# A change to a kernel

A Trainium2 kernel in raw Bass. Each change is traced through the code before it is run; then its result is given, and at the end why.

## The inputs

From the reference program:

~~~python
kernel_name = 'mk_conv_preact_d2_conv_nhwc1024_r4_2fc4df'
~~~

The reference program's inputs, by name, type and shape:

~~~text
x: float32 [4, 16, 16, 256]
L0_conv_w_in: float32 [8, 16]
L0_conv_w_qk: float32 [256, 128]
L0_conv_w_out: float32 [16, 8]
L0_conv_rel_bias: float32 [32, 8]
L1_conv_w_qkv: float32 [768, 256]
L1_conv_w_out: float32 [256, 256]
~~~

## The kernel

This version passes the check below. Parts that the changes do not touch are left out, as marked.

~~~python
import math
from contextlib import ExitStack
import numpy as np
import concourse.bass as bass
from concourse import mybir
F32 = mybir.dt.float32
F32R = mybir.dt.float32r
ALU = mybir.AluOpType
ACT = mybir.ActivationFunctionType
AX = mybir.AxisListType
P = 128
BATCH, HEIGHT, WIDTH, CH = 4, 16, 16, 256
TOK = HEIGHT * WIDTH
TT = TOK // P
CT = CH // P
HD = 16
HA = 8
HB = 16
CHUNK = 4 * WIDTH
NCH = TOK // CHUNK
GRP = 32
GC = CH // GRP
EPS = 1e-5
SCALE = HD ** -0.5
LOWEST = float(np.finfo(np.float32).min)
NBUCKET = 32
MAXDIST = 32
UNITS = 2 * BATCH
BLK = 8
BW = 512
TOEP = CH + P
NDIAG = 512
C_ID, C_GRP, C_SUB, C_HEAD, C_QUAD, C_HALF, C_PAIR, C_LOW = (0, P, 2 * P) + tuple(2 * P + HD + n for n in (0, 8, 12, 14, 18))
C_END = C_LOW + 1
# ... lines 35 to 46 left out
    half, exact = NBUCKET // 2, NBUCKET // 4
# ... lines 48 to 52 left out
def build(nc, x, w_in, w_qk, w_outa, rel_bias, w_qkv, w_outb, consts, buckets, out):
    with ExitStack() as ctx:
        def sb(name, shape, dt=F32):
            return ctx.enter_context(nc.sbuf_tensor(name, shape, dt))
        def sem(name):
            return ctx.enter_context(nc.semaphore(name))
        X = sb("X", [P, BATCH, TT, CH])
# ... lines 60 to 65 left out
        Rs = sb("Rs", [P, BATCH, GRP])
        eps = sb("eps", [P, 1])
        warm = sb("warm", [P, 2])
        avg = sb("avg", [P, P])
        con = sb("con", [P, C_END])
        minus = sb("minus", [P, P], F32R)
        rb = sb("rb", [NBUCKET, HA])
        Km = sb("Km", [P, 2, 4, TOK], F32R)
        Tk = sb("Tk", [P, HA, TOEP])
        Tq = sb("Tq", [P, HA, TOEP])
        win = sb("win", [HA, HEIGHT])
        wouta = sb("wouta", [HEIGHT, HA])
        WinK = sb("WinK", [P, TT, P])
        WoutK = sb("WoutK", [P, TT, P])
        WQh, WQl, WKh, WKl = (sb(n, [P, 2, P], F32R) for n in ("WQh", "WQl", "WKh", "WKl"))
        WTh = sb("WTh", [P, CT, 3 * CH], F32R)
        WTl = sb("WTl", [P, CT, 3 * CH], F32R)
        WoT = sb("WoT", [P, 2, CH])
        XRh = sb("XRh", [P, CH], F32R)
        XRl = sb("XRl", [P, CH], F32R)
        QH = sb("QH", [P, 2, CH], F32R)
        QF = sb("QF", [P, 2, CH])
        KF = sb("KF", [P, 2, CH])
        Qst = sb("Qst", [P, 2, 2, CH], F32R)
        MRING = 11
        QM = sb("QM", [P, MRING, CH], F32R)
        KH = sb("KH", [P, 2, 2, CH], F32R)
        KL = sb("KL", [P, 2, 2, CH], F32R)
        VA = sb("VA", [P, 3, 2, HA, 32])
        XT = sb("XT", [P, CT, TOK])
        XTh = sb("XTh", [P, CT, TOK], F32R)
        XTl = sb("XTl", [P, CT, TOK], F32R)
        bst = sb("bst", [P, CT, 6])
        agg = sb("agg", [P, CT, 2])
        gm = sb("gm", [P, CT])
# ... lines 101 to 106 left out
        KORDER = (0, 0, 1, 2, 3, 2, 1)
        WINDOW = (0, 1, 5, 3)
# ... lines 109 to 111 left out
        QRING = 3
        Qk = sb("Qk", [P, QRING, BW])
        VB = sb("VB", [P, 2, NCH, HB, 32])
        PT = sb("PT", [P, BLK, BW])
# ... lines 116 to 122 left out
        NM = sb("NM", [P, 2, 32])
        DRING = 3
        D = sb("D", [P, DRING, BW], F32R)
        OS = sb("OS", [P, 2, BW])
        RC = sb("RC", [P, 2, 16])
        ON = sb("ON", [P, 2, 2, P])
        OT = sb("OT", [P, 2, 2, P])
        Y = sb("Y", [P, 2, CH])
        bank = [ctx.enter_context(nc.psum_tensor(f"bank{n}", [P, BW], F32)) for n in range(8)]
        S_BANK, Z_BANK, O_BANK, F_BANK, G_BANK = 0, 2, 4, 6, 7
        rows = nc.dram_tensor("bias_rows", (HA, NDIAG), F32, kind="Internal").ap()
# ... lines 134 to 137 left out
        TPARTS = 4
        toep_in = [sem(f"toep_in{n}") for n in range(TPARTS)]
        y_out = [sem(f"y_out{half}") for half in range(2)]
        fills, dve_fills = sem("fills"), sem("dve_fills")
        rounded = sem("rounded")
        spread_ready = sem("spread_ready")
        small_done, small_ready = sem("small_done"), sem("small_ready")
        diag_done, diag_ready = sem("diag_done"), sem("diag_ready")
        wqk_done, wqk_ready = sem("wqk_done"), sem("wqk_ready")
        wb_done, wb_ready, wl_ready = sem("wb_done"), sem("wb_ready"), sem("wl_ready")
        tq_done, tq_ready = sem("tq_done"), sem("tq_ready")
        part_ready, mean_done, mu_ready = sem("part_ready"), sem("mean_done"), sem("mu_ready")
        cent_ready, cent_pool, sq_ready = sem("cent_ready"), sem("cent_pool"), sem("sq_ready")
        part2_ready, var_done, sd_ready, rs_ready = sem("part2_ready"), sem("var_done"), sem("sd_ready"), sem("rs_ready")
        xn_dve, xn_pool = sem("xn_dve"), sem("xn_pool")
        xr_done, xr_ready, xrl_ready = sem("xr_done"), sem("xr_ready"), sem("xrl_ready")
        q_done, k_done, v_done = sem("q_done"), sem("k_done"), sem("v_done")
        qh_ready, kh_ready, q_ready, k_ready, v_ready = (sem(n) for n in ("qh_ready", "kh_ready", "q_ready", "k_ready", "v_ready"))
        vx_ready = sem("vx_ready")
        xt_done, gm_done, gv_done, xt_ready, xf_ready, xl_ready = (sem(n) for n in ("xt_done", "gm_done", "gv_done", "xt_ready", "xf_ready", "xl_ready"))
        agg_ready, mom_ready, gve_ready, grs_ready, gnb_ready = (sem(n) for n in ("agg_ready", "mom_ready", "gve_ready", "grs_ready", "gnb_ready"))
        stat_step = sem("stat_step")
        s_done, max_ready, da_ready, d_ready = (sem(n) for n in ("s_done", "max_ready", "da_ready", "d_ready"))
        km_ready, qk_ready = sem("km_ready"), sem("qk_ready")
        zb_ready, qm_ready = sem("zb_ready"), sem("qm_ready")
        z_done, p_ready, pv_done, os_ready = sem("z_done"), sem("p_ready"), sem("pv_done"), sem("os_ready")
        t1_done, rc_ready, on_ready, t2_done, ot_ready, f_done = (sem(n) for n in ("t1_done", "rc_ready", "on_ready", "t2_done", "ot_ready", "f_done"))
        res_ready = sem("res_ready")
        block = ctx.enter_context(nc.Block())
        def is_a(i):
            return i < BATCH
        def halves(i):
            return i + 1 if is_a(i) else BATCH + 2 * (i - BATCH + 1)
        def grouped(t, b):
            return t[:, b].rearrange("p t (g c) -> p t g c", c=GC)
        def spread(t, b):
            return t[:, b].unsqueeze(1).unsqueeze(3).to_broadcast([P, TT, GRP, GC])
        def v_total(i):
            return i + 1 if is_a(i) else BATCH + 2 * (i - BATCH + 1)
        LAG = 4
        STEPS = UNITS * BLK + 12
        IN_A, IN_B = range(BATCH), range(BATCH, UNITS)
        XR_A, Q_A, K_A, V_A = -8, -6, -4, -2
        XT_B, GM_B, GV_B, Q_B, K_B, V_B = -9, -8, -7, -4, -3, -2
        FINISH = [(range(UNITS - 1), (10, 13), (12, 15), (13, 16), (15, 18)),
                  (range(UNITS - 1, UNITS), (10, 13), (12, 15), (13, 16), (14, 17))]
        def units_a(units):
            return [i for i in units if i in IN_A]
        def units_b(units):
            return [i for i in units if i in IN_B]
        def due(t, when, units):
            i, rest = divmod(t - when, BLK)
            return [i] if rest == 0 and i in units else []
        AHEAD = 2
        GROUPS = [(0, 1), (1, 2), (2, BATCH)]
        SUM_BANK = [O_BANK + 1, O_BANK, O_BANK + 1]
        @block.sync
        def _(sp):
# ... lines 196 to 198 left out
            for b in range(1, BATCH):
                sp.dma_start(X[:, b], x[b].rearrange("(t p) c -> p t c", p=P)).then_inc(x_in[b], 16)
            sp.wait_ge(diag_ready, 1)
            sp.dma_start(rows, diag).then_inc(rows_out, 16)
            sp.wait_ge(rows_out, 16)
            for n in range(TPARTS):
                h0, h1 = n * HA // TPARTS, (n + 1) * HA // TPARTS
                sp.dma_start(Tk[:, h0:h1, :], bass.AP(rows.tensor, h0 * NDIAG, [[1, P], [NDIAG, h1 - h0], [1, TOEP]])).then_inc(toep_in[n], 16)
            sp.dma_start(wqkv, w_qkv.rearrange("(a p) c -> p a c", p=P)).then_inc(wqkv_in, 16)
            sp.dma_start(woutb, w_outb.rearrange("(a p) c -> p a c", p=P)).then_inc(woutb_in, 16)
# ... lines 209 to 216 left out
        def _(pool):
            pool.wait_ge(win_in, 16)
            nc.gpsimd.tensor_copy(wins, win[:].unsqueeze(2).to_broadcast([HA, HEIGHT, WIDTH])).then_inc(spread_ready, 1)
            pool.wait_ge(wouta_in, 16)
            nc.gpsimd.tensor_copy(woutas, wouta[:].unsqueeze(2).to_broadcast([HEIGHT, HA, HD])).then_inc(spread_ready, 1)
            nc.gpsimd.memset(VA[:, :, :, :, HD:], 1.0).then_inc(fills, 1)
            nc.gpsimd.memset(mhalf[:], -0.5).then_inc(fills, 1)
            for n in range(2):
                pool.wait_ge(fills, 2 + 3 * n)
                nc.gpsimd.memset(VB[:, n, 1:, :, HD:], 1.0).then_inc(fills, 1)
                pool.wait_ge(fills, 3 + 3 * n)
                nc.gpsimd.memset(VB[0:CHUNK, n, 0, :, HD:], 1.0).then_inc(fills, 1)
                pool.wait_ge(fills, 4 + 3 * n)
                nc.gpsimd.memset(VB[CHUNK:, n, 0], 0.0).then_inc(fills, 1)
            pool.wait_ge(fills, 8)
            def center(g):
                pool.wait_ge(mu_ready, g)
                for b in range(*GROUPS[g]):
                    nc.gpsimd.tensor_tensor(grouped(Xc, b), grouped(X, b), spread(Mu, b), op=ALU.subtract).then_inc(cent_pool, 1)
            def scale(g, b):
                pool.wait_ge(rs_ready, g + 1)
                nc.gpsimd.tensor_tensor(grouped(Xn, b)[:, :, ::-1, ::-1], grouped(Xc, b), spread(Rs, b), op=ALU.mult).then_inc(xn_pool, 1)
            def diagonal(i, u):
                idx = i * BLK + u
                pool.wait_ge(max_ready, idx + 1)
                if idx >= DRING:
                    pool.wait_ge(z_done, idx - DRING + 1)
                nc.gpsimd.tensor_tensor(D[:, idx % DRING, 0:CH].rearrange("p (h q) -> p h q", h=2),
                                        con[:, C_ID:C_ID + P].unsqueeze(1).to_broadcast([P, 2, P]),
                                        NM[:, i % 2, 2 * u:2 * u + 2].unsqueeze(2).to_broadcast([P, 2, P]), op=ALU.mult).then_inc(da_ready, 1)
            def high_and_low(i):
                pool.wait_ge(qh_ready, i + 1)
                if i >= 2:
                    pool.wait_ge(qm_ready, BLK * (i - 1))
                nc.gpsimd.tensor_tensor(Qst[:, i % 2], QF[:], QH[:].bitcast(F32), op=ALU.add).then_inc(q_ready, 1)
            def low_keys(i):
                pool.wait_ge(kh_ready, i + 1)
                nc.gpsimd.tensor_tensor(KL[:, i % 2], KF[:], KH[:, i % 2].bitcast(F32), op=ALU.subtract).then_inc(k_ready, 1)
            def head_queries(i, u):
                b, idx = i - BATCH, (i - BATCH) * BLK + u
                c, g = u // 2, u % 2
                if u == 0:
                    pool.wait_ge(qh_ready, i + 1)
                if idx >= QRING:
                    pool.wait_ge(z_done, i * BLK + u - QRING + 1)
                nc.gpsimd.tensor_tensor(
                    Qk[:, idx % QRING, :].rearrange("p (a v q) -> p v a q", a=4, v=2),
                    Qn[:, b % 2, g, c * CHUNK:(c + 1) * CHUNK].unsqueeze(1).unsqueeze(1).to_broadcast([P, 2, 4, CHUNK]),
                    con[:, C_HEAD:C_HEAD + 8].rearrange("p (v a) -> p v a", v=2).unsqueeze(3).to_broadcast([P, 2, 4, CHUNK]),
                    op=ALU.mult).then_inc(qk_ready, 1)
            def scale_b(b):
                if b:
                    pool.wait_ge(xf_ready, b)
                pool.wait_ge(gve_ready, b + 1)
                nc.gpsimd.tensor_tensor(grs[:], gve[:], mhalf[:], op=ALU.pow).then_inc(grs_ready, 1)
            def window_values(b, ahead):
                n = b % 2
                pool.wait_ge(v_ready, v_total(BATCH + b))
                pool.wait_ge(grs_ready, b + 1)
                if ahead < BATCH * BLK:
                    pool.wait_ge(da_ready, ahead + 1)
                else:
                    pool.wait_ge(qk_ready, ahead - BATCH * BLK + 1)
                nc.gpsimd.tensor_copy(VB[0:CHUNK, n, 0, :, 0:HD], VB[0:CHUNK, n, 1, :, 0:HD]).then_inc(vx_ready, 1)
                pool.wait_ge(vx_ready, 3 * b + 1)
                nc.gpsimd.tensor_copy(VB[0:CHUNK, n, 2, :, 0:HD], VB[0:CHUNK, n, 3, :, 0:HD]).then_inc(vx_ready, 1)
                pool.wait_ge(vx_ready, 3 * b + 2)
                nc.gpsimd.tensor_copy(VB[CHUNK:, n, 2, :, 0:HD], VB[CHUNK:, n, 1, :, 0:HD]).then_inc(vx_ready, 1)
                pool.wait_ge(vx_ready, 3 * b + 3)
            center(1)
            center(2)
# ... lines 288 to 305 left out
        def _(pe):
            ident = con[:, C_ID:C_ID + P]
            def small_weights():
                pe.wait_ge(con_in, 16)
                pe.wait_ge(spread_ready, 2)
                small = bank[Z_BANK]
                for t in range(TT):
                    lhs = wins[:, t * 8:(t + 1) * 8, :].rearrange("h c f -> h (c f)")
                    nc.tensor.matmul(small[:, t * HA:(t + 1) * HA], lhs, con[0:HA, C_ID:C_ID + HA], start=True, stop=True)
                lhs = woutas.rearrange("c h f -> c (h f)")
                nc.tensor.matmul(small[:, 64:64 + HEIGHT], lhs, con[0:HEIGHT, C_ID:C_ID + HEIGHT], start=True, stop=True).then_inc(small_done, 1)
            def bias_rows():
                pe.wait_ge(rb_in, 16)
                pe.wait_ge(hot_in, 16)
                nc.tensor.matmul(bank[Z_BANK + 1][0:HA, :], rb[:], hot, start=True, stop=True).then_inc(diag_done, 1)
            def query_key_weights():
                pe.wait_ge(con_in, 16)
                pe.wait_ge(wqk_in, 16)
                for a in range(2):
                    last = nc.tensor.transpose(bank[S_BANK][:, a * P:(a + 1) * P], wqk[:, a, :], ident)
                last.then_inc(wqk_done, 1)
            def query_bias(h):
                if h == 0:
                    pe.wait_ge(small_ready, 2)
                    pe.wait_ge(diag_ready, 1)
                pe.wait_ge(toep_in[h * TPARTS // HA], 16)
                if h >= 2:
                    pe.wait_ge(tq_ready, h - 1)
                for w in range(3):
                    last = nc.tensor.transpose(bank[Z_BANK + h % 2][:, w * P:(w + 1) * P], Tk[:, h, w * P:(w + 1) * P], ident)
                last.then_inc(tq_done, 1)
            def moments(g, which, ready, done):
                b0, b1 = GROUPS[g]
                pe.wait_ge(ready, g + 1)
                if g == 2:
                    pe.wait_ge(rs_ready, 1)
                col = 256 * which
                for t in range(TT):
                    last = nc.tensor.matmul(bank[SUM_BANK[g]][:, col:col + (b1 - b0) * GRP], avg[:],
                                            Part[:, which, b0:b1, t, :], start=(t == 0), stop=(t == TT - 1))
                last.then_inc(done, 1)
            def wait_bank_f(i):
                if i > 0:
                    if is_a(i - 1):
                        pe.wait_ge(k_ready if i == 1 else kh_ready, i)
                    else:
                        pe.wait_ge(kh_ready, i)
            def project_a(i, step):
                f = bank[G_BANK if step % 2 else F_BANK]
                if step == 0:
                    if i == 0:
                        pe.wait_ge(xn_dve, 1)
                        pe.wait_ge(small_ready, 2)
                    else:
                        pe.wait_ge(xn_pool, i)
                    wait_bank_f(i)
                    for t in range(TT):
                        last = nc.tensor.matmul(f[:, 0:CH], WinK[:, t, :], Xn[:, i, t, :], start=(t == 0), stop=(t == TT - 1))
                    last.then_inc(xr_done, 1)
                if step == 1:
                    if i == 0:
                        pe.wait_ge(wqk_ready, 4)
                    else:
                        pe.wait_ge(v_ready, v_total(i - 1))
                    pe.wait_ge(xr_ready, i + 1)
                    for n, (w, v) in enumerate(((WQh, XRh), (WQl, XRh), (WQh, XRl))):
                        if v is XRl:
                            pe.wait_ge(xrl_ready, i + 1)
                        for t in range(2):
                            last = nc.tensor.matmul(f[:, t * CH:(t + 1) * CH], w[:, t, :], v[:, ::-1],
                                                    start=(n + t == 0), stop=(n == 2), skip_group_check=True)
                    last.then_inc(q_done, 1)
                if step == 2:
                    for n, (w, v) in enumerate(((WKh, XRh), (WKl, XRh), (WKh, XRl))):
                        for t in range(2):
                            last = nc.tensor.matmul(f[:, t * CH:(t + 1) * CH], w[:, t, :], v[:],
                                                    start=(n + t == 0), stop=(n == 2), skip_group_check=True)
                    last.then_inc(k_done, 1)
                if step == 3:
                    pe.wait_ge(qh_ready if i else q_ready, i + 1)
                    for m in range(2):
                        for t in range(TT):
                            last = nc.tensor.matmul(f[:, m * P:(m + 1) * P], Xn[:, i, t, m * P:(m + 1) * P], WinK[:, t, :],
                                                    start=(t == 0), stop=(t == TT - 1))
                    last.then_inc(v_done, 1)
            def project_b(i, step):
# ... lines 392 to 401 left out
                if step == 1:
                    pe.wait_ge(agg_ready, b + 1)
                    pe.wait_ge(v_ready, v_total(i - 1))
                    nc.tensor.matmul(m[:, 0:CT], con[:, C_GRP:C_GRP + P], agg[:, :, 0], start=True, stop=True).then_inc(gm_done, 1)
                if step == 2:
                    pe.wait_ge(mom_ready, b + 1)
                    nc.tensor.matmul(m[:, 4:4 + CT], con[:, C_GRP:C_GRP + P], mom[:], start=True, stop=True).then_inc(gv_done, 1)
                if step in (3, 4):
                    if step == 3:
# ... lines 411 to 416 left out
                    for n, (w, v) in enumerate(((WTh, XTh), (WTl, XTh), (WTh, XTl))):
                        if step == 3 and v is XTl:
                            pe.wait_ge(xl_ready, b + 1)
                        for g in range(2):
                            for k in range(CT):
                                col = (step - 3) * CH + g * P
                                last = nc.tensor.matmul(f[:, g * TOK:(g + 1) * TOK], w[:, k, col:col + P], v[:, k, :],
                                                        start=(n + g + k == 0), stop=(n == 2 and k == CT - 1), skip_group_check=True)
                    last.then_inc(q_done if step == 3 else k_done, 1)
                if step == 5:
                    f = m
                    pe.wait_ge(qh_ready, i + 1)
                    for n, (w, v) in enumerate(((WTh, XTh), (WTl, XTh), (WTh, XTl))):
                        for t in range(TT):
                            for k in range(CT):
                                last = nc.tensor.matmul(f[:, t * CH:(t + 1) * CH], v[:, k, t * P:(t + 1) * P], w[:, k, 2 * CH:],
                                                        start=(n + t + k == 0), stop=(n == 2 and k == CT - 1), skip_group_check=True)
                    last.then_inc(v_done, 1)
            def scores_a(i, u):
                s = bank[S_BANK + u % 2]
                queries = QM[:, (i * BLK + u) % MRING, :]
                pe.wait_ge(qm_ready, i * BLK + u + 1)
                for nt in range(2):
                    last = nc.tensor.matmul(s[:, nt * CH:(nt + 1) * CH], queries[:, nt * P:(nt + 1) * P], KH[:, i % 2, u // 4, :], start=(nt == 0), stop=(nt == 1), skip_group_check=True)
                return last
            def scores_b(i, u):
                b = i - BATCH
                c, g = u // 2, u % 2
                if u < 2:
                    pe.wait_ge(km_ready, 2 * b + g + 1)
                keys = Km[:, g, :, :]
                if c == 0:
                    rhs = keys[:, :, 0:CHUNK].unsqueeze(2).to_broadcast([P, 4, 2, CHUNK])
                else:
                    rhs = keys[:, :, (c - 1) * CHUNK:(c + 1) * CHUNK]
                return nc.tensor.matmul(bank[S_BANK + u % 2][:], Qs[:, b % 2, g, c].rearrange("p v q -> p (v q)"), rhs,
                                        start=True, stop=True)
            def shifted_a(i, u):
                z = bank[Z_BANK + u % 2]
                n, q = i % 2, u // 4
                zs = z[:].rearrange("p (s n) -> p s n", s=2)
                nc.tensor.matmul(z[:], minus[:], D[:, (i * BLK + u) % DRING, 0:CH].unsqueeze(1).to_broadcast([P, 2, CH]),
                                 start=True, stop=False, skip_group_check=True)
                for s in range(2):
                    for keys in (KH, KL):
                        last = nc.tensor.matmul(zs[:, s, :], keys[:, n, q, s * P:(s + 1) * P], QM[:, (i * BLK + u) % MRING, :],
                                                start=False, stop=(s == 1 and keys is KL), skip_group_check=True)
                return last
            def shifted_b(i, u):
                z = bank[Z_BANK + u % 2]
                b = i - BATCH
                c, g = u // 2, u % 2
                nc.tensor.matmul(z[:], minus[:], D[:, (i * BLK + u) % DRING, :], start=True, stop=False, skip_group_check=True)
                pe.wait_ge(qk_ready, b * BLK + u + 1)
                w = WINDOW[c] * CHUNK
                return nc.tensor.matmul(z[:], Kf[:, b % 3, g, w:w + 2 * CHUNK], Qk[:, (b * BLK + u) % QRING, :],
                                        start=False, stop=True, skip_group_check=True)
            def scores(i, u):
                idx = i * BLK + u
                if u == 0:
                    pe.wait_ge(q_ready, i + 1)
                    if is_a(i):
                        pe.wait_ge(kh_ready, i + 1)
                if idx >= 2:
                    pe.wait_ge(max_ready, idx - 1)
                (scores_a if is_a(i) else scores_b)(i, u).then_inc(s_done, 1)
            def shifted(i, u):
                idx = i * BLK + u
                if is_a(i):
                    pe.wait_ge(da_ready, idx + 1)
                else:
                    pe.wait_ge(d_ready, idx - BATCH * BLK + 1)
                if u == 0:
                    pe.wait_ge(k_ready if is_a(i) else kh_ready, i + 1)
                if idx >= 2:
                    pe.wait_ge(p_ready, idx - 1)
                (shifted_a if is_a(i) else shifted_b)(i, u).then_inc(z_done, 1)
            def values(i, half):
                o = bank[O_BANK + half]
# ... lines 496 to 560 left out
            def weights_b(n):
                if n == 0:
                    pe.wait_ge(wqkv_in, 16)
                    pe.wait_ge(rs_ready, 2)
                else:
                    pe.wait_ge(wl_ready, n)
                if n == 3:
                    pe.wait_ge(woutb_in, 16)
                for m in range(4):
                    if n < 3:
                        src = wqkv[:, 2 * n + m % 2, (m // 2) * P:(m // 2 + 1) * P]
                    else:
                        src = woutb[:, m % 2, (m // 2) * P:(m // 2 + 1) * P]
                    last = nc.tensor.transpose(bank[O_BANK][:, m * P:(m + 1) * P], src, ident)
                last.then_inc(wb_done, 1)
            pe.wait_ge(dve_fills, 1)
            moments(0, 0, part_ready, mean_done)
            bias_rows()
            query_key_weights()
            moments(0, 1, part2_ready, var_done)
            small_weights()
            moments(1, 0, part_ready, mean_done)
            project_a(0, 0)
            moments(2, 0, part_ready, mean_done)
            project_a(0, 1)
            project_a(0, 2)
            query_bias(0)
            query_bias(1)
            moments(1, 1, part2_ready, var_done)
            pe.wait_ge(rounded, 1)
            for t in range(STEPS):
                if t < UNITS * BLK:
                    scores(t // BLK, t % BLK)
                if 0 <= t - LAG < UNITS * BLK:
                    shifted((t - LAG) // BLK, (t - LAG) % BLK)
                if t < 3:
                    query_bias(2 * t + 2)
                    query_bias(2 * t + 3)
                if t == 0:
                    project_a(0, 3)
                if t == 1:
                    moments(2, 1, part2_ready, var_done)
                if t in (4, 5, 7, 9):
                    weights_b((4, 5, 7, 9).index(t))
                for step, when in enumerate((XR_A, Q_A, K_A, V_A)):
                    for i in due(t, when, IN_A[1:]):
                        project_a(i, step)
# ... lines 608 to 622 left out
        def _(dve):
            V = nc.vector
            V.memset(avg[:], 1.0 / (TOK * GC)).then_inc(dve_fills, 1)
            V.memset(eps[:], EPS).then_inc(dve_fills, 1)
            def part_sums(g, src, which, done):
                b0, b1 = GROUPS[g]
                V.tensor_reduce(Part[:, which, b0:b1].rearrange("p b t g -> p (b t g)"),
                                src[:, b0:b1].rearrange("p b t (g c) -> p (b t g) c", c=GC), AX.X, ALU.add).then_inc(done, 1)
# ... lines 631 to 653 left out
            def small_weights():
                dve.wait_ge(con_in, 16)
                dve.wait_ge(small_done, 1)
                sub = con[:, C_SUB:C_SUB + HD]
                small = bank[Z_BANK]
                V.tensor_tensor(WinK[:].rearrange("p t (h f) -> p (t h) f", f=HD),
                                small[:, 0:TT * HA].unsqueeze(2).to_broadcast([P, TT * HA, HD]),
                                sub.unsqueeze(1).to_broadcast([P, TT * HA, HD]), op=ALU.mult).then_inc(small_ready, 1)
                V.tensor_tensor(WoutK[:].rearrange("p t (c f) -> p (t c) f", f=WIDTH),
                                small[:, 64:64 + HEIGHT].unsqueeze(2).to_broadcast([P, HEIGHT, WIDTH]),
                                sub.unsqueeze(1).to_broadcast([P, HEIGHT, WIDTH]), op=ALU.mult).then_inc(small_ready, 1)
            def query_key_weights():
                dve.wait_ge(wqk_done, 1)
                for k, (high, low) in enumerate(((WQh, WQl), (WKh, WKl))):
                    src = bank[S_BANK][:, 0:2 * P].rearrange("p (h k d) -> p h k d", k=2, d=HD)[:, :, k, :]
                    src = src.unsqueeze(2).to_broadcast([P, HA, 2, HD])
                    high, low = (w[:].rearrange("p t (h r d) -> p (t h) r d", r=2, d=HD) for w in (high, low))
                    V.tensor_copy(high, src).then_inc(wqk_ready, 1)
                    dve.wait_ge(wqk_ready, 2 * k + 1)
                    V.tensor_tensor(low, src, high.bitcast(F32), op=ALU.subtract).then_inc(wqk_ready, 1)
            def low_xr(i):
                dve.wait_ge(xr_ready, i + 1)
                if i:
                    dve.wait_ge(k_done, i)
                V.tensor_tensor(XRl[:], bank[F_BANK][:, 0:CH], XRh[:].bitcast(F32), op=ALU.subtract).then_inc(xrl_ready, 1)
            def queries_keys(i, which):
                if is_a(i):
                    f = bank[G_BANK if which == 0 else F_BANK]
                    if which == 0:
                        dve.wait_ge(qh_ready, i + 1)
                        V.tensor_tensor(Qst[:, i % 2].rearrange("p t n -> p (t n)"), f[:],
                                        QH[:].rearrange("p t n -> p (t n)").bitcast(F32), op=ALU.add).then_inc(q_ready, 1)
                    else:
                        dve.wait_ge(kh_ready, i + 1)
                        V.tensor_tensor(KL[:, i % 2].rearrange("p t n -> p (t n)"), f[:],
                                        KH[:, i % 2].rearrange("p t n -> p (t n)").bitcast(F32), op=ALU.subtract).then_inc(k_ready, 1)
                else:
                    b = i - BATCH
                    if which == 0:
# ... lines 693 to 695 left out
                        for v in range(2):
                            last = V.tensor_scalar(Qs[:, b % 2, :, :, v, :], Qn[:, b % 2].rearrange("p g (c q) -> p g c q", c=NCH),
                                                   con[:, C_HALF + v:C_HALF + v + 1], None, ALU.mult)
                        last.then_inc(q_ready, 1)
            def low_weights(n):
                dve.wait_ge(wb_ready, n + 1)
                src = bank[O_BANK][:].rearrange("p (k r) -> p k r", k=2)
                V.tensor_tensor(WTl[:, :, n * CH:(n + 1) * CH], src, WTh[:, :, n * CH:(n + 1) * CH].bitcast(F32),
                                op=ALU.subtract).then_inc(wl_ready, 1)
            def low_x(b):
                dve.wait_ge(xf_ready, b + 1)
                if b:
                    dve.wait_ge(v_done, BATCH + b)
                V.tensor_tensor(XTl[:], XT[:], XTh[:].bitcast(F32), op=ALU.subtract).then_inc(xl_ready, 1)
# ... lines 710 to 754 left out
            def block_max(i, u):
                dve.wait_ge(s_done, i * BLK + u + 1)
                s = bank[S_BANK + u % 2]
                if i >= 2 and is_a(i - 2):
                    dve.wait_ge(da_ready, (i - 2) * BLK + u + 1)
                elif i >= 2:
                    dve.wait_ge(d_ready, (i - 2 - BATCH) * BLK + u + 1)
                if is_a(i):
                    if i == 0:
                        dve.wait_ge(tq_ready, u + 1)
                    for nt in range(2):
                        half = s[:, nt * CH:(nt + 1) * CH]
                        last = V.tensor_tensor_reduce(half, half, Tq[:, u, nt * P:nt * P + CH],
                                                      1.0, LOWEST, ALU.add, ALU.max, NM[:, i % 2, 2 * u + nt:2 * u + nt + 1])
                    last.then_inc(max_ready, 1)
                else:
                    V.tensor_reduce(NM[:, i % 2, 4 * u:4 * u + 4], s[:].rearrange("p (h m) -> p h m", h=4), AX.X, ALU.max).then_inc(max_ready, 1)
            def diagonal(i, u):
                idx = i * BLK + u
                n = 4
                dve.wait_ge(max_ready, idx + 1)
                dve.wait_ge(z_done, idx - DRING + 1)
                V.tensor_tensor(D[:, idx % DRING, 0:n * P].rearrange("p (h q) -> p h q", h=n),
                                con[:, C_ID:C_ID + P].unsqueeze(1).to_broadcast([P, n, P]),
                                NM[:, i % 2, n * u:n * u + n].unsqueeze(2).to_broadcast([P, n, P]), op=ALU.mult).then_inc(d_ready, 1)
            def biased(i, u):
                z = bank[Z_BANK + u % 2][:].rearrange("p (s n) -> p s n", s=2)
                dve.wait_ge(z_done, i * BLK + u + 1)
                strip = Tk[:, u, :]
                strip = bass.AP(strip.tensor, strip.offset, [strip.ap[0], [P, 2], [1, CH]])
                V.tensor_tensor(z, z, strip, op=ALU.add).then_inc(zb_ready, 1)
            def divide(i, half):
                n = (halves(i - 1) if i else 0) + (0 if is_a(i) else half)
# ... lines 788 to 800 left out
            def residual(i, half):
                n = (halves(i - 1) if i else 0) + (0 if is_a(i) else half)
                o = bank[O_BANK + 1] if is_a(i) else bank[O_BANK + half]
                dve.wait_ge(f_done, n + 1)
                if is_a(i):
                    V.tensor_tensor(X1[:, i].rearrange("p t c -> p (t c)"), o[:], X[:, i].rearrange("p t c -> p (t c)"),
                                    op=ALU.add).then_inc(res_ready, 1)
                else:
                    b = i - BATCH
                    if b:
                        dve.wait_ge(y_out[half], 16 * b)
                    V.tensor_tensor(Y[:, half], o[:, 0:CH], X1[:, b, half, :], op=ALU.add).then_inc(res_ready, 1)
            norm_x(0, 0)
            norm_x(0, 1)
            dve.wait_ge(diag_done, 1)
            V.tensor_copy(diag, bank[Z_BANK + 1][0:HA, :]).then_inc(diag_ready, 1)
            norm_x(0, 2)
            norm_x(1, 0)
# ... lines 819 to 822 left out
            norm_x(2, 0)
            V.tensor_scalar(minus[:], con[:, C_ID:C_ID + P], 0.0, -1.0, ALU.mult, ALU.add).then_inc(rounded, 1)
            low_xr(0)
            norm_x(2, 1)
# ... lines 827 to 867 left out
        def _(act):
            A = nc.scalar
            act.dma_start(con[:], consts).then_inc(con_in, 16)
            act.dma_start(win[:], w_in).then_inc(win_in, 16)
            act.dma_start(wouta[:], w_outa).then_inc(wouta_in, 16)
# ... lines 873 to 875 left out
            def squares(b):
                if b == 0:
                    act.wait_ge(cent_ready, 1)
                else:
                    act.wait_ge(cent_pool, b)
                A.activation(Sq[:, b], Xc[:, b], ACT.Square).then_inc(sq_ready, 1)
            def deviation(g):
                b0, b1 = GROUPS[g]
                act.wait_ge(var_done, g + 1)
                A.activation(Sd[:, b0:b1].rearrange("p b g -> p (b g)"), bank[SUM_BANK[g]][:, 256:256 + (b1 - b0) * GRP],
                             ACT.Sqrt, bias=eps[:]).then_inc(sd_ready, 1)
            def weights_b(n):
                act.wait_ge(wb_done, n + 1)
                src = bank[O_BANK][:].rearrange("p (k r) -> p k r", k=2)
                dst = WTh[:, :, n * CH:(n + 1) * CH] if n < 3 else WoT[:]
                A.activation(dst, src, ACT.Copy).then_inc(wb_ready, 1)
            def projected(i, which):
                f = bank[G_BANK if which == 1 else F_BANK]
                if is_a(i):
                    if which == 0:
                        act.wait_ge(xr_done, i + 1)
                        if i:
                            act.wait_ge(k_done, i)
                        A.activation(XRh[:], f[:, 0:CH], ACT.Copy).then_inc(xr_ready, 1)
                    if which == 1:
                        act.wait_ge(q_done, i + 1)
                        if i:
                            act.wait_ge(q_ready, i)
                        last = A.activation(QH[:].rearrange("p t n -> p (t n)"), f[:], ACT.Copy, scale=con[:, C_LOW:C_LOW + 1])
                        if i:
                            last = A.activation(QF[:].rearrange("p t n -> p (t n)"), f[:], ACT.Copy)
                        last.then_inc(qh_ready, 1)
                    if which == 2:
                        act.wait_ge(k_done, i + 1)
                        if i >= 2:
                            act.wait_ge(z_done, BLK * (i - 1))
                            act.wait_ge(k_ready, i)
                        last = A.activation(KH[:, i % 2].rearrange("p t n -> p (t n)"), f[:], ACT.Copy)
                        if i:
                            last = A.activation(KF[:].rearrange("p t n -> p (t n)"), f[:], ACT.Copy)
                        last.then_inc(kh_ready, 1)
                else:
                    b = i - BATCH
                    if which == 0:
                        act.wait_ge(gnb_ready, b + 1)
                        if b:
                            act.wait_ge(v_done, i)
                        for dst, ready in ((XTh, xt_ready), (XT, xf_ready)):
                            for k in range(CT):
                                last = A.activation(dst[:, k, :], f[:, k * TOK:(k + 1) * TOK], ACT.Identity,
                                                    bias=gnb[:, k:k + 1], scale=grs[:, k:k + 1])
                            last.then_inc(ready, 1)
                    if which == 1:
                        act.wait_ge(q_done, i + 1)
                        if b >= 2:
                            act.wait_ge(qk_ready, BLK * (b - 1))
                        A.activation(Qn[:, b % 2].rearrange("p g n -> p (g n)"), f[:], ACT.Copy).then_inc(qh_ready, 1)
                    if which == 2:
                        act.wait_ge(k_done, i + 1)
                        if b >= 3:
                            act.wait_ge(z_done, BLK * (i - 2))
                        src = f[:].rearrange("p (g n) -> p g n", g=2)
                        for slot, c, m in ((0, 0, 1), (1, 0, 4), (5, 2, 1), (6, 1, 1)):
                            last = A.activation(Kf[:, b % 3, :, slot * CHUNK:(slot + m) * CHUNK],
                                                src[:, :, c * CHUNK:(c + m) * CHUNK], ACT.Copy)
                        last.then_inc(kh_ready, 1)
            def head_queries(i, u):
                idx = i * BLK + u
                if u == 0:
                    act.wait_ge(q_ready, i + 1)
                if idx >= MRING:
                    act.wait_ge(z_done, idx - MRING + 1)
                A.activation(QM[:, idx % MRING, :], Qst[:, i % 2, u // 4, :].bitcast(F32), ACT.Copy,
                             scale=con[:, C_PAIR + u % 4:C_PAIR + u % 4 + 1]).then_inc(qm_ready, 1)
            def head_keys(i, g):
                b = i - BATCH
                act.wait_ge(kh_ready, i + 1)
                if b:
                    act.wait_ge(s_done, BLK * (i - 1) + 7 + g)
                for a in range(4):
                    last = A.activation(Km[:, g, a, :], Kf[:, b % 3, g, CHUNK:CHUNK + TOK], ACT.Copy,
                                        scale=con[:, C_QUAD + a:C_QUAD + a + 1])
                last.then_inc(km_ready, 1)
            def probabilities(i, u):
                if is_a(i):
                    act.wait_ge(zb_ready, i * BLK + u + 1)
                else:
                    act.wait_ge(z_done, i * BLK + u + 1)
                if i >= 1 and u % 4 == 0:
                    act.wait_ge(pv_done, 2 * (i - 1) + u // 4 + 1)
                A.activation(PT[:, u, :], bank[Z_BANK + u % 2][:], ACT.Exp, scale=SCALE).then_inc(p_ready, 1)
            def unnormalised(i, half):
                act.wait_ge(pv_done, 2 * i + half + 1)
                if i:
                    act.wait_ge(t1_done, halves(i - 1) - (0 if is_a(i - 1) else 1 - half))
                w = CH if is_a(i) else BW
                A.activation(OS[:, half, 0:w], bank[O_BANK + half][:, 0:w], ACT.Copy).then_inc(os_ready, 1)
            def normalised(i, half):
                n = (halves(i - 1) if i else 0) + (0 if is_a(i) else half)
                t2 = bank[O_BANK + half]
                act.wait_ge(t2_done, n + 1)
                if i:
                    act.wait_ge(f_done, halves(i - 1) - (0 if is_a(i - 1) else 1 - half))
                A.activation(OT[:, 0 if is_a(i) else half].rearrange("p a b -> p (a b)"), t2[:, 0:2 * P], ACT.Copy).then_inc(ot_ready, 1)
            def query_bias(h):
                act.wait_ge(tq_done, h + 1)
                A.activation(Tq[:, h, :], bank[Z_BANK + h % 2][:, 0:TOEP], ACT.Copy).then_inc(tq_ready, 1)
            squares(0)
            deviation(0)
            projected(0, 0)
            squares(1)
            projected(0, 1)
            projected(0, 2)
            query_bias(0)
            head_queries(0, 0)
            query_bias(1)
            head_queries(0, 1)
            deviation(1)
            squares(2)
            squares(3)
            for t in range(STEPS):
                if t < 3:
                    query_bias(2 * t + 2)
                    query_bias(2 * t + 3)
                if t == 1:
                    deviation(2)
                    A.activation(warm[:, 1:2], eps[:], ACT.Exp)
                if t in (4, 5, 7, 9):
                    weights_b((4, 5, 7, 9).index(t))
                if 0 <= t - LAG < UNITS * BLK:
                    probabilities((t - LAG) // BLK, (t - LAG) % BLK)
                ahead = t + AHEAD
                if ahead < BATCH * BLK:
                    head_queries(ahead // BLK, ahead % BLK)
                for step, when in enumerate((XR_A, Q_A, K_A)):
                    for i in due(t, when, IN_A[1:]):
                        projected(i, step)
                for step, when in enumerate((GV_B + 1, Q_B, K_B)):
                    for i in due(t, when, IN_B):
                        projected(i, step)
                for units, pv, t1, t2, out_step in FINISH:
                    for half in range(2):
                        for i in due(t, t2[half], units_b(units)):
# ... lines 1019 to 1027 left out
def kernel(x, L0_conv_w_in, L0_conv_w_qk, L0_conv_w_out, L0_conv_rel_bias, L1_conv_w_qkv, L1_conv_w_out):
# ... lines 1029 to 1038 left out
    aps = {name: nc.dram_tensor(name, a.shape, mybir.dt.from_np(a.dtype), kind="ExternalInput").ap() for name, a in arrays.items()}
    out = nc.dram_tensor("y", (BATCH, TOK, CH), F32, kind="ExternalOutput").ap()
# ... lines 1041 to 1044 left out
~~~

## The check

Each version is built for the chip and then run in the instruction-level simulator with its race detector on. The run must end, and the outputs must be finite and agree with the reference within bounds. A version can fail by a data race, a semaphore race, a deadlock, NaN or inf, wrong values, a read of memory that it has not written, or a refusal by the build. The simulator fills memory that was never written with NaN and refuses most reads of bytes that still belong to an earlier tile.

## Change 1, to the kernel above

~~~diff
--- before.py
+++ after.py
@@ -72,7 +72,6 @@
         rb = sb("rb", [NBUCKET, HA])
         Km = sb("Km", [P, 2, 4, TOK], F32R)
         Tk = sb("Tk", [P, HA, TOEP])
-        Tq = sb("Tq", [P, HA, TOEP])
         win = sb("win", [HA, HEIGHT])
         wouta = sb("wouta", [HEIGHT, HA])
         WinK = sb("WinK", [P, TT, P])
@@ -87,8 +86,7 @@
         QF = sb("QF", [P, 2, CH])
         KF = sb("KF", [P, 2, CH])
         Qst = sb("Qst", [P, 2, 2, CH], F32R)
-        MRING = 11
-        QM = sb("QM", [P, MRING, CH], F32R)
+        HR = 2 * HD
         KH = sb("KH", [P, 2, 2, CH], F32R)
         KL = sb("KL", [P, 2, 2, CH], F32R)
         VA = sb("VA", [P, 3, 2, HA, 32])
@@ -145,7 +143,6 @@
         diag_done, diag_ready = sem("diag_done"), sem("diag_ready")
         wqk_done, wqk_ready = sem("wqk_done"), sem("wqk_ready")
         wb_done, wb_ready, wl_ready = sem("wb_done"), sem("wb_ready"), sem("wl_ready")
-        tq_done, tq_ready = sem("tq_done"), sem("tq_ready")
         part_ready, mean_done, mu_ready = sem("part_ready"), sem("mean_done"), sem("mu_ready")
         cent_ready, cent_pool, sq_ready = sem("cent_ready"), sem("cent_pool"), sem("sq_ready")
         part2_ready, var_done, sd_ready, rs_ready = sem("part2_ready"), sem("var_done"), sem("sd_ready"), sem("rs_ready")
@@ -159,7 +156,7 @@
         stat_step = sem("stat_step")
         s_done, max_ready, da_ready, d_ready = (sem(n) for n in ("s_done", "max_ready", "da_ready", "d_ready"))
         km_ready, qk_ready = sem("km_ready"), sem("qk_ready")
-        zb_ready, qm_ready = sem("zb_ready"), sem("qm_ready")
+        zb_ready = sem("zb_ready")
         z_done, p_ready, pv_done, os_ready = sem("z_done"), sem("p_ready"), sem("pv_done"), sem("os_ready")
         t1_done, rc_ready, on_ready, t2_done, ot_ready, f_done = (sem(n) for n in ("t1_done", "rc_ready", "on_ready", "t2_done", "ot_ready", "f_done"))
         res_ready = sem("res_ready")
@@ -247,7 +244,7 @@
             def high_and_low(i):
                 pool.wait_ge(qh_ready, i + 1)
                 if i >= 2:
-                    pool.wait_ge(qm_ready, BLK * (i - 1))
+                    pool.wait_ge(z_done, BLK * (i - 1))
                 nc.gpsimd.tensor_tensor(Qst[:, i % 2], QF[:], QH[:].bitcast(F32), op=ALU.add).then_inc(q_ready, 1)
             def low_keys(i):
                 pool.wait_ge(kh_ready, i + 1)
@@ -324,16 +321,6 @@
                 for a in range(2):
                     last = nc.tensor.transpose(bank[S_BANK][:, a * P:(a + 1) * P], wqk[:, a, :], ident)
                 last.then_inc(wqk_done, 1)
-            def query_bias(h):
-                if h == 0:
-                    pe.wait_ge(small_ready, 2)
-                    pe.wait_ge(diag_ready, 1)
-                pe.wait_ge(toep_in[h * TPARTS // HA], 16)
-                if h >= 2:
-                    pe.wait_ge(tq_ready, h - 1)
-                for w in range(3):
-                    last = nc.tensor.transpose(bank[Z_BANK + h % 2][:, w * P:(w + 1) * P], Tk[:, h, w * P:(w + 1) * P], ident)
-                last.then_inc(tq_done, 1)
             def moments(g, which, ready, done):
                 b0, b1 = GROUPS[g]
                 pe.wait_ge(ready, g + 1)
@@ -434,10 +421,10 @@
                     last.then_inc(v_done, 1)
             def scores_a(i, u):
                 s = bank[S_BANK + u % 2]
-                queries = QM[:, (i * BLK + u) % MRING, :]
-                pe.wait_ge(qm_ready, i * BLK + u + 1)
+                r0 = u % 4 * HR
+                queries = Qst[r0:r0 + HR, i % 2, u // 4, :]
                 for nt in range(2):
-                    last = nc.tensor.matmul(s[:, nt * CH:(nt + 1) * CH], queries[:, nt * P:(nt + 1) * P], KH[:, i % 2, u // 4, :], start=(nt == 0), stop=(nt == 1), skip_group_check=True)
+                    last = nc.tensor.matmul(s[:, nt * CH:(nt + 1) * CH], queries[:, nt * P:(nt + 1) * P], KH[r0:r0 + HR, i % 2, u // 4, :], start=(nt == 0), stop=(nt == 1), skip_group_check=True)
                 return last
             def scores_b(i, u):
                 b = i - BATCH
@@ -453,13 +440,13 @@
                                         start=True, stop=True)
             def shifted_a(i, u):
                 z = bank[Z_BANK + u % 2]
-                n, q = i % 2, u // 4
+                n, q, r0 = i % 2, u // 4, u % 4 * HR
                 zs = z[:].rearrange("p (s n) -> p s n", s=2)
                 nc.tensor.matmul(z[:], minus[:], D[:, (i * BLK + u) % DRING, 0:CH].unsqueeze(1).to_broadcast([P, 2, CH]),
                                  start=True, stop=False, skip_group_check=True)
                 for s in range(2):
                     for keys in (KH, KL):
-                        last = nc.tensor.matmul(zs[:, s, :], keys[:, n, q, s * P:(s + 1) * P], QM[:, (i * BLK + u) % MRING, :],
+                        last = nc.tensor.matmul(zs[:, s, :], keys[r0:r0 + HR, n, q, s * P:(s + 1) * P], Qst[r0:r0 + HR, n, q, :],
                                                 start=False, stop=(s == 1 and keys is KL), skip_group_check=True)
                 return last
             def shifted_b(i, u):
@@ -584,8 +571,6 @@
             moments(2, 0, part_ready, mean_done)
             project_a(0, 1)
             project_a(0, 2)
-            query_bias(0)
-            query_bias(1)
             moments(1, 1, part2_ready, var_done)
             pe.wait_ge(rounded, 1)
             for t in range(STEPS):
@@ -593,9 +578,6 @@
                     scores(t // BLK, t % BLK)
                 if 0 <= t - LAG < UNITS * BLK:
                     shifted((t - LAG) // BLK, (t - LAG) % BLK)
-                if t < 3:
-                    query_bias(2 * t + 2)
-                    query_bias(2 * t + 3)
                 if t == 0:
                     project_a(0, 3)
                 if t == 1:
@@ -761,10 +743,10 @@
                     dve.wait_ge(d_ready, (i - 2 - BATCH) * BLK + u + 1)
                 if is_a(i):
                     if i == 0:
-                        dve.wait_ge(tq_ready, u + 1)
+                        dve.wait_ge(toep_in[u * TPARTS // HA], 16)
                     for nt in range(2):
                         half = s[:, nt * CH:(nt + 1) * CH]
-                        last = V.tensor_tensor_reduce(half, half, Tq[:, u, nt * P:nt * P + CH],
+                        last = V.tensor_tensor_reduce(half, half, Tk[:, u, nt * P:nt * P + CH],
                                                       1.0, LOWEST, ALU.add, ALU.max, NM[:, i % 2, 2 * u + nt:2 * u + nt + 1])
                     last.then_inc(max_ready, 1)
                 else:
@@ -939,14 +921,6 @@
                             last = A.activation(Kf[:, b % 3, :, slot * CHUNK:(slot + m) * CHUNK],
                                                 src[:, :, c * CHUNK:(c + m) * CHUNK], ACT.Copy)
                         last.then_inc(kh_ready, 1)
-            def head_queries(i, u):
-                idx = i * BLK + u
-                if u == 0:
-                    act.wait_ge(q_ready, i + 1)
-                if idx >= MRING:
-                    act.wait_ge(z_done, idx - MRING + 1)
-                A.activation(QM[:, idx % MRING, :], Qst[:, i % 2, u // 4, :].bitcast(F32), ACT.Copy,
-                             scale=con[:, C_PAIR + u % 4:C_PAIR + u % 4 + 1]).then_inc(qm_ready, 1)
             def head_keys(i, g):
                 b = i - BATCH
                 act.wait_ge(kh_ready, i + 1)
@@ -977,26 +951,16 @@
                 if i:
                     act.wait_ge(f_done, halves(i - 1) - (0 if is_a(i - 1) else 1 - half))
                 A.activation(OT[:, 0 if is_a(i) else half].rearrange("p a b -> p (a b)"), t2[:, 0:2 * P], ACT.Copy).then_inc(ot_ready, 1)
-            def query_bias(h):
-                act.wait_ge(tq_done, h + 1)
-                A.activation(Tq[:, h, :], bank[Z_BANK + h % 2][:, 0:TOEP], ACT.Copy).then_inc(tq_ready, 1)
             squares(0)
             deviation(0)
             projected(0, 0)
             squares(1)
             projected(0, 1)
             projected(0, 2)
-            query_bias(0)
-            head_queries(0, 0)
-            query_bias(1)
-            head_queries(0, 1)
             deviation(1)
             squares(2)
             squares(3)
             for t in range(STEPS):
-                if t < 3:
-                    query_bias(2 * t + 2)
-                    query_bias(2 * t + 3)
                 if t == 1:
                     deviation(2)
                     A.activation(warm[:, 1:2], eps[:], ACT.Exp)
@@ -1004,9 +968,6 @@
                     weights_b((4, 5, 7, 9).index(t))
                 if 0 <= t - LAG < UNITS * BLK:
                     probabilities((t - LAG) // BLK, (t - LAG) % BLK)
-                ahead = t + AHEAD
-                if ahead < BATCH * BLK:
-                    head_queries(ahead // BLK, ahead % BLK)
                 for step, when in enumerate((XR_A, Q_A, K_A)):
                     for i in due(t, when, IN_A[1:]):
                         projected(i, step)
~~~

### Trace

1. The hunks, in order.
   - `Tq` is removed.
   - `MRING` and `QM` are removed, and `HR = 2 * HD` = 32 is added.
   - Semaphores `tq_done`, `tq_ready` and `qm_ready` are removed.
   - Pool `high_and_low` waits on `z_done` instead of `qm_ready`, with the same count `BLK * (i - 1)`.
   - PE `query_bias` and its calls are removed (banks 2 and 3).
   - `scores_a` reads `Qst` and `KH` on partitions r0 to r0+31.
   - `shifted_a` reads `KH`, `KL` and `Qst` on the same rows.
   - `block_max` waits on `toep_in[u * TPARTS // HA]` and reads `Tk`.
   - ACT `head_queries` and `query_bias`, with their calls, are removed.

2. Does `Tk` hold the values that `Tq` held? The load is `bass.AP(rows.tensor, h0 * NDIAG, [[1, P], [NDIAG, h1 - h0], [1, TOEP]])`, so Tk[p, h, j] = rows[h, p + j]. The old transpose gave Tq[p, h, 128w + c] = Tk[c, h, 128w + p] = rows[h, c + 128w + p], which is Tk[p, h, 128w + c]. Each block is symmetric. For nt = 1 the columns run 128 to 383, within `TOEP` = 384. The values are equal.

3. Who writes `Tk` before DVE reads it? The sync DMA for part n covers heads 2n and 2n+1 and adds 16 to `toep_in[n]`. `block_max(0, u)` waits for part u // 2: u = 0 part 0, u = 3 part 1, u = 7 part 3. The full 16 means all the data has landed, as the Trainium skill's DMA page states. Later units follow on the DVE queue. `biased(0, u)` needs `z_done`, hence `da_ready`, hence `max_ready` from `block_max(0, u)`, so it cannot precede that wait. The DMA itself waits on `diag_ready`, which DVE raises in its prologue before any block maximum, so no cycle arises.

4. Do 32 rows replace the mask? `QM` was `Qst` scaled by `con[:, C_PAIR + u % 4 ...]`. The construction of `con` is left out, but `WQh` is laid out as `"p t (h r d) -> p (t h) r d"` with r = 2 and d = 16, so head u sits in tile u // 4 on rows 32(u % 4) to 32(u % 4) + 31. u = 0 gives 0:32, u = 5 gives 32:64 in tile 1, u = 7 gives 96:128. Four `C_PAIR` columns fit four groups of two 16-row parts. Given a 0/1 mask, the products dropped were zeros. `KH` and `KL` hold the same h, r, d order through `WKh`, and carry the high and low query rows against the same key.

5. Are the operands legal? Stationary and moving operands are both F32R and start on the same partition, 0, 32, 64 or 96, with K = 32. The tensor engine page of the Trainium skill lists these four starts for row tiles. Stationary M = 128, moving N = 256, output 128 partitions in half of one bank. `D` and `minus` still span 128 rows.

6. Can row tiles collide in PSUM? The two `scores_a` products of one u share one row tile. Bank S_BANK + u % 2 is next written by u + 2, after `pe.wait_ge(max_ready, idx - 1)`: idx = 2 waits for 1, so tile 0 is done before tile 64 writes. For bank Z, `p_ready` at idx - 1 does the same.
   Inside `shifted_a` a full 128-row matmul precedes four 32-row ones in the same bank. The PSUM page warns about different row tiles of one tiling mode writing one bank at once. A full-array matmul uses every row group, so it is not a disjoint row tile of that mode, and MATMULs start and complete in program order. The skill does not describe this mixed pair directly; a small doubt remains.

7. Accumulation flags. In `scores_a`, nt = 0 starts and clears the whole bank's bits on all four quadrants; nt = 1 finds them clear and overwrites. In `shifted_a` the full matmul covers 512 columns, then four products add. The flags are unaltered, and M stays 128, so all quadrants are covered.

8. Is `Qst` written before PE reads it? `scores` at u = 0 waits `q_ready` i + 1 and `kh_ready` i + 1. For i = 0 `queries_keys` on DVE raises it, for i = 1 to 3 Pool's `high_and_low` does. `shifted` adds `k_ready` i + 1 for `KL`, on the same PE queue after `scores` of that unit.

9. Is `Qst` overwritten too early? Slot i % 2 is rewritten for i = 2 after `z_done` 8 and for i = 3 after 16. `z_done` 8 comes from `shifted(0, 7)`, the last reader of slot 0; all scores of unit 0 were issued before it. `KH` has `z_done` at the same counts in `projected`. The slot is free.

10. Can the new `z_done` wait stall Pool for ever? `shifted(0, 7)` needs `da_ready` 8 from Pool's `diagonal(0, 7)`. If Pool issued `high_and_low(2)` ahead of that diagonal, the wait would be circular. The Pool loop is left out. PE projects the queries of unit 2 at t = 16 - 6 = 10, while score 7 is at t = 7. If Pool issues diagonal 10 at t = 10, that instruction already waits `z_done` 10 - 3 + 1 = 8, the same value. The printed lines show no inversion; only a Pool lag above three steps would create one. For i = 3 the figures shift by 8.

11. Which waits left with PE `query_bias`? `small_ready` 2 and `diag_ready` 1 protected banks 2 and 3. `project_a(0, 0)` still waits `small_ready` 2 on PE, which covers bank 2. Bank 3 is first rewritten by `shifted(0, 1)` under `da_ready` 2, which follows `max_ready` 2, which follows `toep_in[0]`, `rows_out` and `diag_ready` 1. The copy out of bank 3 has finished. Bank 0 after `query_key_weights` is covered by `wqk_ready` 4 in `project_a(0, 1)`.

12. Which waits left with ACT? `head_queries` waited `q_ready` i + 1 and a `z_done` count. `projected` keeps `q_ready` i for `QH`/`QF` and `k_ready` i for `KF`. Are the increments of `q_ready` by different engines still ordered? DVE raises 1; ACT `projected(1, 1)` waits for it before `qh_ready` 2, which Pool needs for 2. Pool raises 2 to 4 on one queue. DVE's fifth needs `qh_ready` 5, thus `q_done` 5 from PE at t = 28, after PE waited `q_ready` 4 at t = 24. `k_ready` 1 from DVE precedes Pool's second through `wait_bank_f(1)`.

13. Leftover names: `C_PAIR` remains defined, and every printed use of `Tq`, `QM` and the removed semaphores is gone. SBUF use shrinks by 12,288 bytes for `Tq` and 11,264 for `QM` per partition.

14. Weighing. Values, first writes, slot reuse and bank reuse all close. The riskiest new access is the rewrite of `Qst[:, i % 2]` now that PE reads it directly, and `pool.wait_ge(z_done, BLK * (i - 1))` closes it. The residual doubts are the unseen Pool order and the 128-row matmul followed by 32-row ones in one bank. The forecast is that the version passes.

Verdict before the run: it passes the check (chance of passing: 82 in 100).

### Result

The version passed the check. It also gave the right result on a Trainium2 chip.

## Why change 1 passed

A near version failed with a data race:

~~~text
PsumBankConflict: PSUM bank conflict (core 0): PE WRITE(bank2) and the earlier Activation READ(bank2) both use PSUM bank 2, partitions 0-31, and nothing orders them: the earlier instruction is Activation instruction #24 and engine PE is only synchronized with Activation instructions through #22.
Prior Instruction I-2490 : ACT Activation wait:S[tq_done]>=7 out=[dt.float32@Tq_set+2304:[[3072, 128], [1, 384]]] in=[dt.float32@bank2_set:[[512, 128], [1, 384]], 0, 1, 0] func=ActivationFunctionType.Copy  update:S[tq_ready]++1
[cut]
~~~

From that version to this one (the hunks that bear on the fault; 3 others are left out):

~~~diff
--- before.py
+++ after.py
@@ -324,14 +322,4 @@
                     last = nc.tensor.transpose(bank[S_BANK][:, a * P:(a + 1) * P], wqk[:, a, :], ident)
                 last.then_inc(wqk_done, 1)
-            def query_bias(h):
-                if h == 0:
-                    pe.wait_ge(small_ready, 2)
-                    pe.wait_ge(diag_ready, 1)
-                pe.wait_ge(toep_in[h * TPARTS // HA], 16)
-                if h >= 2:
-                    pe.wait_ge(tq_ready, h - 1)
-                for w in range(3):
-                    last = nc.tensor.transpose(bank[Z_BANK + h % 2][:, w * P:(w + 1) * P], Tk[:, h, w * P:(w + 1) * P], ident)
-                last.then_inc(tq_done, 1)
             def moments(g, which, ready, done):
                 b0, b1 = GROUPS[g]
@@ -593,7 +579,4 @@
                 if 0 <= t - LAG < UNITS * BLK:
                     shifted((t - LAG) // BLK, (t - LAG) % BLK)
-                if t < 3:
-                    query_bias(2 * t + 2)
-                    query_bias(2 * t + 3)
                 if t == 0:
                     project_a(0, 3)
@@ -761,8 +744,8 @@
                 if is_a(i):
                     if i == 0:
-                        dve.wait_ge(tq_ready, u + 1)
+                        dve.wait_ge(toep_in[u * TPARTS // HA], 16)
                     for nt in range(2):
                         half = s[:, nt * CH:(nt + 1) * CH]
-                        last = V.tensor_tensor_reduce(half, half, Tq[:, u, nt * P:nt * P + CH],
+                        last = V.tensor_tensor_reduce(half, half, Tk[:, u, nt * P:nt * P + CH],
                                                       1.0, LOWEST, ALU.add, ALU.max, NM[:, i % 2, 2 * u + nt:2 * u + nt + 1])
                     last.then_inc(max_ready, 1)
@@ -969,7 +952,4 @@
                     act.wait_ge(f_done, halves(i - 1) - (0 if is_a(i - 1) else 1 - half))
                 A.activation(OT[:, 0 if is_a(i) else half].rearrange("p a b -> p (a b)"), t2[:, 0:2 * P], ACT.Copy).then_inc(ot_ready, 1)
-            def query_bias(h):
-                act.wait_ge(tq_done, h + 1)
-                A.activation(Tq[:, h, :], bank[Z_BANK + h % 2][:, 0:TOEP], ACT.Copy).then_inc(tq_ready, 1)
             squares(0)
             deviation(0)
@@ -978,13 +958,8 @@
             projected(0, 1)
             projected(0, 2)
-            query_bias(0)
-            query_bias(1)
             deviation(1)
             squares(2)
             squares(3)
             for t in range(STEPS):
-                if t < 3:
-                    query_bias(2 * t + 2)
-                    query_bias(2 * t + 3)
                 if t == 1:
                     deviation(2)
~~~

The weakest place is bank 2 when PE issues `shifted(0, 0)`. In the starting kernel, ACT's `query_bias(6)` reads bank 2 at t = 2, and PE writes that bank again at t = 4. PE's `pe.wait_ge(qm_ready, i * BLK + u + 1)` ordered the two. At t = 4 it waits for 5, and ACT raises the fifth at t = 2 in `head_queries`, behind `query_bias(6)` and `query_bias(7)`.

The near version keeps `query_bias` but has no such wait. Its message names ACT's read under `S[tq_done]>=7` into `Tq_set+2304`. That is h = 6, since 6 × 384 = 2304. The PE write is likely the first matmul of `shifted(0, 0)`. `query_bias(7)` waits only `tq_ready` 6, which covers h = 5. By the printed waits, `da_ready` 1 leads back to `tq_ready` 1, and `scores(0, 4)` through `max_ready` 3 to `tq_ready` 3. The DVE loop is left out, but the message puts PE's knowledge of ACT at #22, short of the read at #24.

This version removes the reader. `block_max` reads `Tk[:, u, nt * P:nt * P + CH]` after `dve.wait_ge(toep_in[u * TPARTS // HA], 16)`, with equal values. The earlier DVE read of bank 2 is closed by `pe.wait_ge(small_ready, 2)` in `project_a(0, 0)`. The rule, from the PSUM page and the message: two engines on one bank and quadrant need ordering.

The trace in hindsight. The forecast was right. Steps 2, 3 and 11 decide it: equal values, a landed load, and banks 2 and 3 free of earlier readers. Steps 11 and 12 omit one removed protection: `pe.wait_ge(qm_ready, i * BLK + u + 1)` also ordered PE after ACT's `query_bias` reads. It is harmless here only because those reads went too, so step 14's choice of `Qst` as the riskiest access misses the place where the near version broke.

The pass and the chip result settle the doubt of step 6 about a 128-row matmul followed by 32-row ones for this kernel, and the Pool order of step 10. Step 10 rested on the left-out Pool loop, step 4 on the left-out construction of `con`.

To carry over. When a staging copy and its semaphore are removed, list every earlier access on the producer's queue that the consumer's wait also ordered, PSUM bank reuse included. Each that conflicts with a later access of the consumer needs another wait or other ordering, or the conflict must itself disappear.
